# Macaron layer: two ternary feed-forward halves around causal softmax mixing

A Trainium2 kernel in raw Bass, and a series of changes to it. Each change is traced through the code, then its result is given.

The kernel runs 8 batches of 1024 by 256 tokens as a software pipeline: `run_parts` emits a "first" part, a loop of 6 "full" turns, a "last full" part and an "end" part. `steps_of` lays the work of each part out in slots, so that one batch's first feed-forward half (A) and scoring (B) run beside the previous batch's mixing (C) and second feed-forward half (D). Every engine walks the same list of steps and acts on its share: the tensor engine multiplies into PSUM banks, the scalar and Vector engines empty them, Pool normalises and adds residuals, and the sync engine moves batches. Buffers are allocated once and reused, and semaphores, together with each engine's queue order, order the reuse. `Num` carries each semaphore count as a first value plus a growth per loop turn.

## The inputs

The reference program's inputs, by name, type and shape:

~~~text
L0_attn_x: float32 [8, 1024, 256]
L0_attn_W1: float32 [256, 256]
L0_attn_b1: float32 [256]
L0_attn_w2: float32 [1, 256]
L0_attn_b2: float32 [1]
L0_attn_Wc: float32 [256, 512]
L0_attn_bc: float32 [256]
L0_ffn_fast_b: float32 [16, 16]
L0_ffn_w_fc: float32 [1024, 256]
L0_ffn_w_proj: float32 [256, 1024]
L0_ffn_u: float32 [1024, 16]
L0_ffn_v: float32 [16, 256]
L0_ffn_gate: float32 []
~~~

## The kernel

This version passes the check below.

~~~python
from contextlib import ExitStack
import concourse.bass as bass
from concourse import mybir
F32 = mybir.dt.float32
F32R = mybir.dt.float32r
ALU = mybir.AluOpType
ACT = mybir.ActivationFunctionType
AX_X = mybir.AxisListType.X
RMAX = bass.bass_isa.ReduceOp.max
P = 128
B, T, D = 8, 1024, 256
H, R = 1024, 16
KT = D // P
HT = H // P
G = 512
GC = G // P
CH = T // P
EPS = 1e-5
NY = D + 2
LAG = 2
LAST_SLOT = 4 * HT + LAG
GROUP_AT = {0: ("A", 0), HT: ("A", 1), 2 * HT: ("D", 0), 3 * HT: ("D", 1)}
SLOTS = {s: [] for s in range(LAST_SLOT)}
SLOTS[0] += [("stats", "A", 1)]
SLOTS[1] += [("exp", "C", 0)]
SLOTS[3] += [("turn", "A", 1)]
SLOTS[5] += [("z", "A", 1)]
for _c in range(CH):
    SLOTS[2 * _c + 1] += [("mix", "C", _c)]
    SLOTS[2 * _c + 2] += [("sum", "C", _c)]
    if _c < CH - 1:
        SLOTS[2 * _c + 3] += [("carry", "C", _c)]
SLOTS[10] += [("stats", "D", 0)]
SLOTS[11] += [("load", "A", 0), ("stats", "B", 0)]
SLOTS[12] += [("turn", "D", 0)]
SLOTS[14] += [("turn", "B", 0), ("z", "D", 0)]
SLOTS[16] += [("hidden", "B", 0, 0)]
SLOTS[18] += [("hidden", "B", 0, 1), ("stats", "D", 1)]
SLOTS[19] += [("load", "A", 1), ("score", "B", 0), ("stats", "B", 1)]
SLOTS[20] += [("turn", "D", 1)]
SLOTS[22] += [("z", "D", 1)]
SLOTS[23] += [("turn", "B", 1)]
SLOTS[26] += [("stats", "N", 0)]
SLOTS[28] += [("hidden", "B", 1, 0)]
SLOTS[29] += [("turn", "N", 0)]
SLOTS[32] += [("hidden", "B", 1, 1)]
SLOTS[33] += [("z", "N", 0), ("score", "B", 1), ("peak", "B", 0)]
class Num:
    def __init__(self, first, each=0, i=None):
        self.first, self.each, self.i = first, each, i
    def __add__(self, n):
        if isinstance(n, Num):
            return Num(self.first + n.first, self.each + n.each, self.i or n.i)
        return Num(self.first + n, self.each, self.i)
    def __sub__(self, n):
        return self + (-n)
    def __rmul__(self, n):
        return Num(n * self.first, n * self.each, self.i)
    def ring(self, m):
        assert self.each % m == 0
        return self.first % m
    @property
    def value(self):
        return self.first if self.each == 0 else self.first + self.each * self.i
def wait(eng, sem, n):
    if n.each == 0 and n.first <= 0:
        return
    assert n.first >= 0, (sem, n.first)
    eng.wait_ge(sem, n.value)
def wait_apart(eng, passed, *waits):
    if all(n.each == 0 for _, n in waits):
        for sem, n in waits:
            wait(eng, sem, n)
        return
    values = [eng.to_reg(n.value) for _, n in waits]
    eng.wait_ge(*passed)
    for (sem, _), value in zip(waits, values):
        eng.wait_ge(sem, value)
class Step:
    def __init__(self, name, **about):
        self.name = name
        self.__dict__.update(about)
def keeps(part, phase):
    return {"first": phase in "ABN", "full": True, "last full": phase != "N", "end": phase in "CD"}[part]
def steps_of(part, before, i=None, each=None):
    at = {k: Num(v, (each or {}).get(k, 0), i) for k, v in before.items()}
    out = []
    turn_of = {}
    def take(kind, n=1):
        now = at[kind]
        at[kind] = now + n
        return now
    def group_of(phase, half):
        if phase == "N":
            return at["batch group"] + per_batch
        return at["batch group"] + (half if phase == "A" or part == "end" else 2 + half)
    per_batch = {"first": 2, "full": 4, "last full": 4, "end": 2}[part]
    def item():
        return take("item")
    slots = range(-1, LAST_SLOT) if part == "first" else range(LAST_SLOT)
    tiles = {}
    for s0, (phase, half) in GROUP_AT.items():
        if keeps(part, phase):
            for j in range(HT):
                tiles[s0 + j] = (phase, half, j)
    for s in slots:
        todo = SLOTS[s] if s >= 0 else [("load", "F", 0), ("load", "F", 1), ("stats", "F", 0), ("turn", "F", 0), ("z", "F", 0)]
        if s in tiles:
            phase, half, j = tiles[s]
            g = group_of(phase, half)
            out.append(Step("up", group=g, tile=HT * g + j, j=j, item=item()))
        for name, phase, *rest in todo:
            if phase != "F" and not keeps(part, phase):
                continue
            half = rest[0]
            kind = "A" if phase in "NF" else phase
            if name == "load":
                if phase == "F" or keeps(part, "N"):
                    batch = at["a batch"] if phase == "F" else at["a batch"] + 1
                    g = None if phase == "F" else group_of("A", half)
                    out.append(Step("load", half=half, batch=batch, group=g))
            elif name == "stats":
                src = {"A": at["a batch"] + (1 if phase == "N" else 0), "B": None, "D": None}[kind]
                out.append(Step("stats", kind=kind, half=half, prep=take("prep"), batch=src,
                                group=group_of("A", half) if kind == "B" else None,
                                chunks=CH * at["c batch"] + GC * (half + 1)))
            elif name == "turn":
                q = take("turn")
                turn_of[phase, half] = q
                g = None if kind == "B" else (Num(0) if phase == "F" else group_of(phase, half))
                out.append(Step("turn", kind=kind, half=half, prep=q, group=g))
            elif name == "z":
                g = Num(0) if phase == "F" else group_of(phase, half)
                out.append(Step("z", group=g, prep=turn_of[phase, half], item=item()))
            elif name == "hidden":
                e = rest[1]
                out.append(Step("hidden", half=half, e=e, number=2 * (2 * at["a batch"] + half) + e,
                                prep=turn_of["B", half], item=item()))
            elif name == "score":
                out.append(Step("score", half=half, number=2 * at["a batch"] + half, batch=at["a batch"],
                                item=item()))
            elif name == "peak":
                out.append(Step("peak", batch=at["a batch"]))
            elif name == "exp":
                out.append(Step("exp", batch=at["c batch"]))
            else:
                c = rest[0]
                out.append(Step(name, c=c, chunk=CH * at["c batch"] + c, batch=at["c batch"],
                                base=at["batch group"]))
        if s - LAG in tiles:
            phase, half, j = tiles[s - LAG]
            g = group_of(phase, half)
            out.append(Step("down", group=g, tile=HT * g + j, j=j))
            if j == HT - 1:
                out.append(Step("land", kind=phase, half=half, group=g, batch=at["c batch"],
                                mixed=Num(0) if part == "first" else CH * at["c batch"] + GC * (half + 1)))
    for step in out:
        if "item" in step.__dict__:
            step.bank = step.item.ring(2)
    at["batch group"] += per_batch
    at["a batch"] += 1
    if part != "first":
        at["c batch"] += 1
    return out, {k: v.first for k, v in at.items()}
ZERO = {"item": 0, "prep": 0, "turn": 0, "batch group": 0, "a batch": 0, "c batch": 0}
FULL_TURNS = B - 2
def program_parts():
    _, after_first = steps_of("first", ZERO)
    _, after_one = steps_of("full", after_first)
    each = {k: after_one[k] - after_first[k] for k in after_one}
    after_loop = {k: after_first[k] + FULL_TURNS * each[k] for k in each}
    _, after_last = steps_of("last full", after_loop)
    return [("first", ZERO), ("full", after_first), ("last full", after_loop), ("end", after_last)], each
def run_parts(eng, do):
    parts, each = program_parts()
    for part, before in parts:
        if part == "full":
            with eng.Fori(0, FULL_TURNS) as i:
                do(steps_of(part, before, i, each)[0], part)
        else:
            do(steps_of(part, before)[0], part)
def macaron(nc, x, W1, b1, w2, b2, Wc, bc, fast_b, w_fc, w_proj, u, v, gate, out):
    ctx = ExitStack()
    with ctx:
        def sb(name, shape, dt=F32):
            return ctx.enter_context(nc.sbuf_tensor(name, shape, dt))
        def sem(name):
            return ctx.enter_context(nc.semaphore(name))
        fcT = sb("fcT", [P, KT, H], F32R)
        projT = sb("projT", [P, HT, D], F32R)
        U = sb("U", [P, H], F32R)
        V = sb("V", [P, KT, P], F32R)
        W1T = sb("W1T", [P, KT, D])
        WcT = sb("WcT", [P, KT, 2 * D])
        fc_scale = sb("fc_scale", [P, HT])
        proj_row = sb("proj_row", [P, 2, D])
        b1c = sb("b1c", [P, KT])
        w2c = sb("w2c", [P, KT])
        bcb = sb("bcb", [P, D])
        b2b = sb("b2b", [P, 1])
        gateb = sb("gateb", [P, 1])
        ident = sb("ident", [P, P])
        ones = sb("ones", [P, P])
        tri_f = sb("tri_f", [P, P])
        tri = sb("tri", [P, P], F32R)
        rest = sb("rest", [P, P], F32R)
        exponent = sb("exponent", [P, GC])
        fc_in = sb("fc_in", [P, HT, D])
        proj_in = sb("proj_in", [P, KT, H])
        W1_in = sb("W1_in", [P, KT, D])
        Wc_in = sb("Wc_in", [P, KT, 2 * D])
        u_in = sb("u_in", [P, HT, R])
        v_in = sb("v_in", [R, D])
        fbT_in = sb("fbT_in", [R, R])
        fc_sum = sb("fc_sum", [P, HT])
        fc_half = sb("fc_half", [P, HT])
        fc_nhalf = sb("fc_nhalf", [P, HT])
        fc_inv = sb("fc_inv", [P, HT])
        proj_sum = sb("proj_sum", [P, KT])
        proj_half = sb("proj_half", [P, KT])
        proj_nhalf = sb("proj_nhalf", [P, KT])
        proj_wide = sb("proj_wide", [P, KT, P])
        below = sb("below", [P, H])
        us = sb("us", [P, HT, R])
        uh = sb("uh", [P, HT, R], F32R)
        ul = sb("ul", [P, HT, R], F32R)
        u_nat = sb("u_nat", [P, HT, P])
        vf = sb("vf", [P, KT, R])
        vh = sb("vh", [P, KT, R], F32R)
        X0 = [sb(f"X0_{h}", [P, GC, D]) for h in range(2)]
        XA = [sb(f"XA_{h}", [P, GC, D]) for h in range(2)]
        XB = [sb(f"XB_{h}", [P, GC, D]) for h in range(2)]
        XO = [sb(f"XO_{h}", [P, GC, D]) for h in range(2)]
        bn = sb("bn", [P, GC, 6])
        moments = sb("moments", [P, GC, 2])
        var_eps = sb("var_eps", [P, GC])
        rstd = sb("rstd", [P, GC])
        xn = [sb(f"xn{n}", [P, GC, D]) for n in range(2)]
        xh = [sb(f"xh{n}", [P, KT, G], F32R) for n in range(2)]
        xl = [sb(f"xl{n}", [P, KT, G], F32R) for n in range(2)]
        zt = [sb(f"zt{n}", [P, G], F32R) for n in range(2)]
        r = [sb(f"r{n}", [P, G]) for n in range(2)]
        sq = [sb(f"sq{n}", [P, G]) for n in range(2)]
        r2h = [sb(f"r2h{n}", [P, G], F32R) for n in range(4)]
        r2l = [sb(f"r2l{n}", [P, G], F32R) for n in range(4)]
        ffn = [sb(f"ffn{n}", [P, 2, D]) for n in range(2)]
        xnT = sb("xnT", [P, KT, T])
        hT = sb("hT", [P, KT, G])
        s_all = sb("s_all", [P, CH])
        row_max = sb("row_max", [P, 1])
        peak = sb("peak", [P, 1])
        minus_peak = sb("minus_peak", [P, 1])
        e = sb("e", [P, CH])
        yh = sb("yh", [P, CH, NY], F32R)
        yl = sb("yl", [P, CH, NY], F32R)
        own = [sb(f"own{n}", [P, D]) for n in range(2)]
        rden = sb("rden", [P, 1])
        pre = [sb(f"pre{n}", [P, D]) for n in range(2)]
        th = [sb(f"th{n}", [P, D]) for n in range(2)]
        bank = [ctx.enter_context(nc.psum_tensor(f"bank{n}", [P, 512], F32)) for n in range(8)]
        work, acc, turned_bank, mix_bank, sum_bank = bank[0:2], bank[2:4], bank[4:6], bank[6], bank[7]
        w_loaded, x_loaded = sem("w_loaded"), [sem(f"x_loaded{h}") for h in range(2)]
        stored = [sem(f"stored{h}") for h in range(2)]
        const_done, dve_prep, act_prep, pe_prep, pool_prep, copy_prep, vector_chain = (
            sem("const_done"), sem("dve_prep"), sem("act_prep"), sem("pe_prep"), sem("pool_prep"),
            sem("copy_prep"), sem("vector_chain"))
        stats_done, moments_done, var_done, rstd_done, xn_ready = (
            sem("stats_done"), sem("moments_done"), sem("var_done"), sem("rstd_done"), sem("xn_ready"))
        turned, hi_done, turn_taken = sem("turned"), sem("hi_done"), sem("turn_taken")
        z_done, zh_done, zl_done = sem("z_done"), sem("zh_done"), sem("zl_done")
        up_done, relu_done, r2h_done, sq_done, r2l_done = (
            sem("up_done"), sem("relu_done"), sem("r2h_done"), sem("sq_done"), sem("r2l_done"))
        down_done, landed, added = sem("down_done"), sem("landed"), sem("added")
        hid_done, tanh_done, score_done, scored = (
            sem("hid_done"), sem("tanh_done"), sem("score_done"), sem("scored"))
        rowmax_done, peak_done, minus_peak_done = sem("rowmax_done"), sem("peak_done"), sem("minus_peak_done")
        exp_done, eh_done, el_done = sem("exp_done"), sem("eh_done"), sem("el_done")
        mix_done, yh_done, yl_done, own_done = sem("mix_done"), sem("yh_done"), sem("yl_done"), sem("own_done")
        sum_done, rden_done, pre_done, gate_done, x2_ready = (
            sem("sum_done"), sem("rden_done"), sem("pre_done"), sem("gate_done"), sem("x2_ready"))
        block = ctx.enter_context(nc.Block())
        def blocks(n):
            if n < 4:
                k, q = n // 2, n % 2
                return ([fc_in[:, 4 * q + m, k * P:(k + 1) * P] for m in range(4)],
                        fcT[:, k, q * 512:(q + 1) * 512])
            if n < 8:
                q = n - 4
                return ([proj_in[:, m % 2, (2 * q + m // 2) * P:(2 * q + m // 2 + 1) * P] for m in range(4)],
                        projT[:, 2 * q:2 * q + 2, :].rearrange("p a b -> p (a b)"))
            if n < 10:
                q = n - 8
                return ([u_nat[:, 4 * q + m, :] for m in range(4)], U[:, q * 512:(q + 1) * 512])
            if n < 11:
                return ([W1_in[:, m % 2, (m // 2) * P:(m // 2 + 1) * P] for m in range(4)],
                        W1T[:, :, :].rearrange("p a b -> p (a b)"))
            if n < 13:
                k = n - 11
                return ([Wc_in[:, m % 2, (m // 2) * D + k * P:(m // 2) * D + (k + 1) * P] for m in range(4)],
                        WcT[:, k, :])
            return ([proj_wide[:, m % 2, :] for m in range(4)],
                    proj_row[:, :, :].rearrange("p a b -> p (a b)"))
        BLOCKS = 14
        FC_TERN, PROJ_TERN, U_READY, WIDE_READY = 1, 2, 3, 4
        NEEDS = [FC_TERN] * 4 + [PROJ_TERN] * 4 + [U_READY] * 2 + [0] * 3 + [WIDE_READY]
        LOADS = 13
        def work_free(eng, steps_before):
            for s in steps_before:
                if s.name == "up":
                    wait(eng, relu_done, s.tile + 1)
                elif s.name == "z":
                    wait(eng, zl_done, s.group + 1)
                elif s.name == "hidden":
                    wait(eng, tanh_done, s.number + 1)
                else:
                    wait(eng, scored, s.number + 1)
        @block.sync
        def _(sp):
            def do(steps, part):
                for s in steps:
                    if s.name == "load":
                        if s.group is not None:
                            wait(sp, added, 2 * (s.group + 1))
                        sp.dma_start(X0[s.half][:, :, :],
                                     x[s.batch.value, s.half * G:(s.half + 1) * G, :]
                                     .rearrange("(c p) d -> p c d", p=P)).then_inc(x_loaded[s.half], 16)
                    elif s.name == "land" and s.kind == "D":
                        wait(sp, added, 2 * (s.group + 1))
                        sp.dma_start(out[s.batch.value, s.half * G:(s.half + 1) * G, :]
                                     .rearrange("(c p) d -> p c d", p=P),
                                     XO[s.half][:, :, :]).then_inc(stored[s.half], 16)
            run_parts(sp, do)
            for h in range(2):
                sp.wait_ge(stored[h], 16 * B)
        @block.gpsimd
        def _(pool):
            nc.gpsimd.memset(ident[:, :], 0.0).then_inc(pool_prep, 1)
            nc.gpsimd.memset(ones[:, :], 1.0).then_inc(pool_prep, 1)
            nc.gpsimd.memset(exponent[:, :], -0.5).then_inc(pool_prep, 1)
            pool.wait_ge(pool_prep, 3)
            nc.gpsimd.affine_select(out=ident[:, :], in_=ident[:, :], compare_op=ALU.not_equal, fill=1.0,
                                    base=0, pattern=[[-1, P]], channel_multiplier=1).then_inc(const_done, 1)
            nc.gpsimd.affine_select(out=tri_f[:, :], in_=ones[:, :], compare_op=ALU.is_ge, fill=0.0,
                                    base=0, pattern=[[1, P]], channel_multiplier=-1).then_inc(const_done, 1)
            def do(steps, part):
                for s in steps:
                    if s.name == "stats":
                        q, src = s.prep, {"A": X0, "B": XA, "D": XB}[s.kind][s.half]
                        wait_apart(pool, (const_done, 2), (moments_done, q + 1))
                        nc.gpsimd.tensor_scalar(var_eps[:, :], moments[:, :, 1], EPS, None, ALU.add)\
                            .then_inc(var_done, 1)
                        wait(pool, var_done, q + 1)
                        wait(pool, xn_ready, q)
                        nc.gpsimd.tensor_tensor(rstd[:, :], var_eps[:, :], exponent[:, :], ALU.pow)\
                            .then_inc(rstd_done, 1)
                        wait_apart(pool, (const_done, 2), (rstd_done, q + 1), (turned, 2 * (q - 1)))
                        for c in range(GC):
                            ins = nc.gpsimd.tensor_scalar(xn[q.ring(2)][:, c, :], src[:, c, :],
                                                          moments[:, c, 0:1], rstd[:, c:c + 1],
                                                          ALU.subtract, ALU.mult)
                        ins.then_inc(xn_ready, 1)
                    elif s.name == "land":
                        g = s.group
                        src, dst = (X0, XA) if s.kind == "A" else (XB, XO)
                        if s.kind == "A":
                            wait(pool, x2_ready, s.mixed)
                        else:
                            wait(pool, stored[s.half], 16 * s.batch)
                        for h in range(2):
                            wait(pool, landed, 2 * g + h + 1)
                            nc.gpsimd.tensor_tensor(dst[s.half][:, 2 * h:2 * h + 2, :],
                                                    src[s.half][:, 2 * h:2 * h + 2, :],
                                                    ffn[h][:, :, :], ALU.add).then_inc(added, 1)
                    elif s.name == "sum":
                        m = s.chunk
                        half, c = s.c // GC, s.c % GC
                        wait(pool, gate_done, m + 1)
                        if c == 0:
                            wait(pool, added, 2 * s.base)
                        nc.gpsimd.tensor_tensor(XB[half][:, c, :], XA[half][:, c, :], th[s.c % 2][:, :],
                                                ALU.add).then_inc(x2_ready, 1)
                    elif s.name == "peak":
                        wait_apart(pool, (const_done, 2), (rowmax_done, s.batch + 1))
                        nc.gpsimd.partition_all_reduce(peak[:, :], row_max[:, :], P, RMAX).then_inc(peak_done, 1)
                        wait_apart(pool, (const_done, 2), (peak_done, s.batch + 1))
                        nc.gpsimd.tensor_scalar(minus_peak[:, :], peak[:, :], -1.0, None, ALU.mult)\
                            .then_inc(minus_peak_done, 1)
            run_parts(pool, do)
        @block.scalar
        def _(act):
            for dst, src in (
                (fc_in[:, :, :], w_fc.rearrange("(t p) d -> p t d", p=P)),
                (proj_in[:, :, :], w_proj.rearrange("(t p) h -> p t h", p=P)),
                (u_in[:, :, :], u.rearrange("(t p) r -> p t r", p=P)),
                (v_in[:, :], v),
                (fbT_in[:, :], fast_b.rearrange("a b -> b a")),
                (gateb[:, :], gate.partition_broadcast(P)),
                (W1_in[:, :, :], W1.rearrange("(t p) d -> p t d", p=P)),
                (Wc_in[:, :, :], Wc.rearrange("(t p) d -> p t d", p=P)),
                (b1c[:, :], b1.rearrange("(n p) -> p n", p=P)),
                (w2c[:, :], w2.rearrange("a (n p) -> p (a n)", p=P)),
                (bcb[:, :], bc.partition_broadcast(P)),
                (b2b[:, :], b2.partition_broadcast(P)),
            ):
                act.dma_start(dst, src, allow_slow_non_contiguous=True).then_inc(w_loaded, 16)
            for n in range(BLOCKS):
                if n % 2 == 0:
                    act.wait_ge(pe_prep, n + 1)
                    nc.scalar.activation(blocks(n)[1], bank[n % 8][:, :], ACT.Copy).then_inc(act_prep, 1)
            act.wait_ge(pe_prep, BLOCKS + 1)
            act.wait_ge(w_loaded, 16 * (LOADS - 1))
            for k in range(KT):
                last = nc.scalar.activation(vf[:, k, :], bank[6][:, k * R:(k + 1) * R], ACT.Copy,
                                            scale=gateb[:, 0:1])
            last.then_inc(act_prep, 1)
            act.wait_ge(act_prep, BLOCKS // 2 + 1)
            nc.scalar.activation(vh[:, :, :], vf[:, :, :], ACT.Copy).then_inc(act_prep, 1)
            act.wait_ge(dve_prep, 5)
            def do(steps, part):
                for s in steps:
                    if s.name == "turn":
                        for k in range(KT):
                            wait(act, turned, 2 * s.prep + k + 1)
                            if s.kind == "B":
                                nc.scalar.activation(xnT[:, k, s.half * G:(s.half + 1) * G],
                                                     turned_bank[k][:, :], ACT.Copy).then_inc(turn_taken, 1)
                            else:
                                nc.scalar.activation(xh[s.group.ring(2)][:, k, :], turned_bank[k][:, :],
                                                     ACT.Copy).then_inc(hi_done, 1)
                    elif s.name == "z":
                        wait(act, z_done, s.group + 1)
                        nc.scalar.activation(zt[s.group.ring(2)][:, :], work[s.bank][:, :], ACT.Copy)\
                            .then_inc(zh_done, 1)
                    elif s.name == "up":
                        t = s.tile
                        wait(act, up_done, t + 1)
                        if t.each or t.first >= 2:
                            wait(act, sq_done, t - 1)
                        nc.scalar.activation(r[t.ring(2)][:, :], work[s.bank][:, :], ACT.Relu,
                                             scale=fc_scale[:, s.j:s.j + 1]).then_inc(relu_done, 1)
                        if t.each or t.first >= 4:
                            wait(act, down_done, 2 * (t - 3))
                        wait(act, relu_done, t + 1)
                        nc.scalar.activation(r2h[t.ring(4)][:, :], r[t.ring(2)][:, :], ACT.Square)\
                            .then_inc(r2h_done, 1)
                    elif s.name == "hidden":
                        wait(act, hid_done, s.number + 1)
                        nc.scalar.activation(hT[:, s.e, :], work[s.bank][:, :], ACT.Tanh,
                                             bias=b1c[:, s.e:s.e + 1]).then_inc(tanh_done, 1)
                    elif s.name == "exp":
                        b = s.batch
                        wait(act, minus_peak_done, b + 1)
                        wait(act, yl_done, CH * b)
                        nc.scalar.activation(e[:, :], s_all[:, :], ACT.Exp, bias=minus_peak[:, 0:1])\
                            .then_inc(exp_done, 1)
                        wait(act, sum_done, CH * b)
                        wait(act, exp_done, b + 1)
                        nc.scalar.activation(yh[:, :, D:D + 1], e[:, :].rearrange("p (c a) -> p c a", a=1),
                                             ACT.Copy).then_inc(eh_done, 1)
                    elif s.name == "mix":
                        wait(act, mix_done, s.chunk + 1)
                        nc.scalar.activation(yh[:, s.c, 0:D], mix_bank[:, 0:D], ACT.Copy,
                                             scale=e[:, s.c:s.c + 1]).then_inc(yh_done, 1)
                    elif s.name == "sum":
                        m = s.chunk
                        wait(act, pre_done, m + 1)
                        wait(act, x2_ready, m - min(s.c, 1))
                        nc.scalar.activation(th[s.c % 2][:, :], pre[s.c % 2][:, :], ACT.Tanh)\
                            .then_inc(gate_done, 1)
            run_parts(act, do)
        @block.vector
        def _(dve):
            chain = [0]
            def then(ins):
                chain[0] += 1
                ins.then_inc(vector_chain, 1)
                dve.wait_ge(vector_chain, chain[0])
            dve.wait_ge(w_loaded, 16 * (LOADS - 1))
            then(nc.vector.tensor_reduce(fc_sum[:, :], fc_in[:, :, :], AX_X, ALU.add, apply_absolute_value=True))
            then(nc.vector.tensor_scalar(fc_scale[:, :], fc_sum[:, :], 1.0 / D, EPS, ALU.mult, ALU.max))
            nc.vector.tensor_scalar(fc_half[:, :], fc_scale[:, :], 0.5, None, ALU.mult)
            nc.vector.tensor_scalar(fc_nhalf[:, :], fc_scale[:, :], -0.5, None, ALU.mult)
            then(nc.vector.reciprocal(fc_inv[:, :], fc_scale[:, :]))
            for t in range(HT):
                part = below[:, (t % 4) * D:(t % 4 + 1) * D]
                then(nc.vector.tensor_scalar(part, fc_in[:, t, :], fc_nhalf[:, t:t + 1], None, ALU.is_lt))
                last = nc.vector.scalar_tensor_tensor(fc_in[:, t, :], fc_in[:, t, :], fc_half[:, t:t + 1], part,
                                                      ALU.is_gt, ALU.subtract)
            last.then_inc(dve_prep, 1)
            dve.wait_ge(const_done, 2)
            then(nc.vector.tensor_reduce(proj_sum[:, :], proj_in[:, :, :], AX_X, ALU.add, apply_absolute_value=True))
            then(nc.vector.tensor_scalar(proj_sum[:, :], proj_sum[:, :], 1.0 / H, EPS, ALU.mult, ALU.max))
            nc.vector.tensor_scalar(proj_half[:, :], proj_sum[:, :], 0.5, None, ALU.mult)
            then(nc.vector.tensor_scalar(proj_nhalf[:, :], proj_sum[:, :], -0.5, None, ALU.mult))
            for t in range(KT):
                then(nc.vector.tensor_scalar(below[:, :], proj_in[:, t, :], proj_nhalf[:, t:t + 1], None, ALU.is_lt))
                then(nc.vector.scalar_tensor_tensor(proj_in[:, t, :], proj_in[:, t, :], proj_half[:, t:t + 1],
                                                    below[:, :], ALU.is_gt, ALU.subtract))
            nc.vector.tensor_copy(tri[:, :], tri_f[:, :]).then_inc(dve_prep, 1)
            for t in range(HT):
                last = nc.vector.tensor_scalar(us[:, t, :], u_in[:, t, :], fc_inv[:, t:t + 1], None, ALU.mult)
            then(last)
            then(nc.vector.tensor_copy(uh[:, :, :], us[:, :, :]))
            then(nc.vector.tensor_tensor(ul[:, :, :], us[:, :, :], uh[:, :, :].bitcast(F32), ALU.subtract))
            for n in range(P // R):
                last = nc.vector.tensor_copy(u_nat[:, :, n * R:(n + 1) * R], (uh, ul)[n % 2][:, :, :].bitcast(F32))
            last.then_inc(dve_prep, 1)
            for t in range(KT):
                last = nc.vector.tensor_scalar(proj_wide[:, t, :], ones[:, :], proj_half[:, t:t + 1], None, ALU.mult)
            last.then_inc(dve_prep, 1)
            nc.vector.tensor_scalar(rest[:, :], tri_f[:, :], -1.0, 1.0, ALU.mult, ALU.add)
            nc.vector.memset(yh[:, :, D + 1:D + 2].bitcast(F32), 0.0)
            nc.vector.memset(yl[:, :, D + 1:D + 2].bitcast(F32), 0.0)
            for n in range(BLOCKS):
                if n % 2 == 1:
                    dve.wait_ge(pe_prep, n + 1)
                    nc.vector.tensor_copy(blocks(n)[1], bank[n % 8][:, :]).then_inc(copy_prep, 1)
            dve.wait_ge(act_prep, BLOCKS // 2 + 2)
            for n in range(P // R):
                if n // 2 % 2 == 0:
                    last = nc.vector.tensor_copy(V[:, :, n * R:(n + 1) * R], vh[:, :, :].bitcast(F32))
                else:
                    last = nc.vector.tensor_tensor(V[:, :, n * R:(n + 1) * R], vf[:, :, :],
                                                   vh[:, :, :].bitcast(F32), ALU.subtract)
            last.then_inc(dve_prep, 1)
            def do(steps, part):
                for s in steps:
                    if s.name == "stats":
                        q, src = s.prep, {"A": X0, "B": XA, "D": XB}[s.kind][s.half]
                        if s.kind == "A":
                            wait(dve, x_loaded[s.half], 16 * (s.batch + 1))
                        elif s.kind == "B":
                            wait(dve, added, 2 * (s.group + 1))
                        else:
                            wait(dve, x2_ready, s.chunks)
                        wait(dve, moments_done, q)
                        for c in range(GC):
                            last = nc.vector.bn_stats(bn[:, c, :], src[:, c, :])
                        last.then_inc(stats_done, 1)
                        wait(dve, xn_ready, q)
                        wait_apart(dve, (const_done, 2), (stats_done, q + 1))
                        for c in range(GC):
                            last = nc.vector.bn_aggr(moments[:, c, :], bn[:, c, :])
                        last.then_inc(moments_done, 1)
                    elif s.name == "turn" and s.kind != "B":
                        g = s.group
                        for k in range(KT):
                            wait(dve, hi_done, 2 * g + k + 1)
                            nc.vector.tensor_tensor(xl[g.ring(2)][:, k, :], turned_bank[k][:, :],
                                                    xh[g.ring(2)][:, k, :].bitcast(F32), ALU.subtract)\
                                .then_inc(turn_taken, 1)
                    elif s.name == "z":
                        low = zt[s.group.ring(2)][P // 2:P, :]
                        wait(dve, zh_done, s.group + 1)
                        nc.vector.tensor_tensor(low, work[s.bank][P // 2:P, :], low.bitcast(F32), ALU.subtract)\
                            .then_inc(zl_done, 1)
                    elif s.name == "up":
                        t = s.tile
                        wait(dve, relu_done, t + 1)
                        nc.vector.tensor_tensor(sq[t.ring(2)][:, :], r[t.ring(2)][:, :], r[t.ring(2)][:, :],
                                                ALU.mult).then_inc(sq_done, 1)
                        wait(dve, r2h_done, t + 1)
                        wait(dve, sq_done, t + 1)
                        nc.vector.tensor_tensor(r2l[t.ring(4)][:, :], sq[t.ring(2)][:, :],
                                                r2h[t.ring(4)][:, :].bitcast(F32), ALU.subtract)\
                            .then_inc(r2l_done, 1)
                    elif s.name == "land":
                        g = s.group
                        for h in range(2):
                            wait(dve, down_done, 2 * (HT * g + HT - 1) + h + 1)
                            if g.each or g.first >= 1:
                                wait(dve, added, 2 * g + h - 1)
                            nc.vector.tensor_tensor(ffn[h][:, :, :],
                                                    acc[h][:, :].rearrange("p (c d) -> p c d", c=2),
                                                    proj_row[:, :, :], ALU.mult).then_inc(landed, 1)
                    elif s.name == "score":
                        wait(dve, score_done, s.number + 1)
                        wait(dve, exp_done, s.batch)
                        nc.vector.tensor_scalar(s_all[:, s.half * GC:(s.half + 1) * GC], work[s.bank][:, 0:GC],
                                                b2b[:, 0:1], None, ALU.add).then_inc(scored, 1)
                    elif s.name == "peak":
                        wait(dve, scored, 2 * (s.batch + 1))
                        nc.vector.reduce_max(row_max[:, :], s_all[:, :], AX_X).then_inc(rowmax_done, 1)
                    elif s.name == "exp":
                        wait(dve, eh_done, s.batch + 1)
                        nc.vector.tensor_tensor(yl[:, :, D:D + 1], e[:, :].rearrange("p (c a) -> p c a", a=1),
                                                yh[:, :, D:D + 1].bitcast(F32), ALU.subtract).then_inc(el_done, 1)
                    elif s.name == "mix":
                        m, c = s.chunk, s.c
                        wait(dve, yh_done, m + 1)
                        nc.vector.scalar_tensor_tensor(yl[:, c, 0:D], mix_bank[:, 0:D], e[:, c:c + 1],
                                                       yh[:, c, 0:D].bitcast(F32), ALU.mult, ALU.subtract)\
                            .then_inc(yl_done, 1)
                        nc.vector.tensor_tensor(own[c % 2][:, :], mix_bank[:, D:2 * D], bcb[:, :], ALU.add)\
                            .then_inc(own_done, 1)
                    elif s.name == "sum":
                        m, c = s.chunk, s.c
                        wait(dve, sum_done, m + 1)
                        wait(dve, pre_done, m)
                        nc.vector.reciprocal(rden[:, :], sum_bank[:, D:D + 1]).then_inc(rden_done, 1)
                        wait(dve, gate_done, m - min(c, 1))
                        wait(dve, own_done, m + 1)
                        wait(dve, rden_done, m + 1)
                        nc.vector.scalar_tensor_tensor(pre[c % 2][:, :], sum_bank[:, 0:D], rden[:, 0:1],
                                                       own[c % 2][:, :], ALU.mult, ALU.add).then_inc(pre_done, 1)
            run_parts(dve, do)
        @block.tensor
        def _(pe):
            pe.wait_ge(w_loaded, 16 * (LOADS - 1))
            pe.wait_ge(const_done, 2)
            for n in range(BLOCKS):
                if NEEDS[n]:
                    pe.wait_ge(dve_prep, NEEDS[n])
                if n >= 8:
                    pe.wait_ge(*((act_prep, (n - 8) // 2 + 1) if n % 2 == 0 else (copy_prep, (n - 8) // 2 + 1)))
                for m, src in enumerate(blocks(n)[0]):
                    last = nc.tensor.transpose(bank[n % 8][:, m * P:(m + 1) * P], src, ident[:, :])
                last.then_inc(pe_prep, 1)
            pe.wait_ge(act_prep, BLOCKS // 2)
            pe.wait_ge(copy_prep, BLOCKS // 2)
            for k in range(KT):
                last = nc.tensor.matmul(bank[6][:, k * R:(k + 1) * R], v_in[:, k * P:(k + 1) * P], fbT_in[:, :],
                                        start=(k == 0), stop=True, skip_group_check=True)
            last.then_inc(pe_prep, 1)
            pe.wait_ge(dve_prep, 5)
            def do(steps, part):
                items = [s for s in steps if "bank" in s.__dict__]
                def claim(s):
                    at = items.index(s)
                    if at >= 2:
                        work_free(pe, [items[at - 2]])
                    elif part != "first":
                        wait(pe, scored, 2 * s_batch)
                        wait(pe, tanh_done, 4 * s_batch)
                        if part == "full" or part == "last full":
                            wait(pe, zl_done, s_group + 1)
                head = next(s for s in steps if s.name in ("exp", "up", "z"))
                exps = [s for s in steps if s.name == "exp"]
                s_batch = exps[0].batch + 1 if exps else None
                ups = [s for s in steps if s.name == "up"]
                s_group = ups[0].group if ups else None
                for s in steps:
                    if s.name == "turn":
                        q = s.prep
                        wait(pe, xn_ready, q + 1)
                        wait(pe, turn_taken, 2 * q)
                        for k in range(KT):
                            for c in range(GC):
                                last = nc.tensor.transpose(turned_bank[k][:, c * P:(c + 1) * P],
                                                           xn[q.ring(2)][:, c, k * P:(k + 1) * P], ident[:, :])
                            last.then_inc(turned, 1)
                    elif s.name == "z":
                        n = s.group.ring(2)
                        wait(pe, turn_taken, 2 * (s.prep + 1))
                        claim(s)
                        for k in range(KT):
                            for x_half in (xh, xl):
                                last = nc.tensor.matmul(work[s.bank][:, :], V[:, k, :], x_half[n][:, k, :],
                                                        start=(k == 0 and x_half is xh),
                                                        stop=(k == KT - 1 and x_half is xl))
                        last.then_inc(z_done, 1)
                    elif s.name == "up":
                        n = s.group.ring(2)
                        cols = slice(s.j * P, (s.j + 1) * P)
                        claim(s)
                        for k in range(KT):
                            for x_half in (xh, xl):
                                nc.tensor.matmul(work[s.bank][:, :], fcT[:, k, cols], x_half[n][:, k, :],
                                                 start=(k == 0 and x_half is xh), stop=False)
                        if s.j == 0:
                            wait(pe, zl_done, s.group + 1)
                        nc.tensor.matmul(work[s.bank][:, :], U[:, cols], zt[n][:, :], start=False, stop=True)\
                            .then_inc(up_done, 1)
                    elif s.name == "down":
                        t, g = s.tile, s.group
                        wait(pe, r2l_done, t + 1)
                        if s.j == 0:
                            wait(pe, landed, 2 * g)
                        for c in range(GC):
                            for half in (r2h, r2l):
                                last = nc.tensor.matmul(acc[c // 2][:, (c % 2) * D:(c % 2 + 1) * D],
                                                        half[t.ring(4)][:, c * P:(c + 1) * P], projT[:, s.j, :],
                                                        start=(s.j == 0 and c % 2 == 0 and half is r2h),
                                                        stop=(s.j == HT - 1 and half is r2l),
                                                        skip_group_check=True)
                            if c % 2 == 1:
                                last.then_inc(down_done, 1)
                    elif s.name == "hidden":
                        wait(pe, turn_taken, 2 * (s.prep + 1))
                        claim(s)
                        for k in range(KT):
                            last = nc.tensor.matmul(work[s.bank][:, :], W1T[:, k, s.e * P:(s.e + 1) * P],
                                                    xnT[:, k, s.half * G:(s.half + 1) * G],
                                                    start=(k == 0), stop=(k == KT - 1))
                        last.then_inc(hid_done, 1)
                    elif s.name == "score":
                        wait(pe, tanh_done, 2 * (s.number + 1))
                        claim(s)
                        for c in range(GC):
                            for k in range(KT):
                                last = nc.tensor.matmul(work[s.bank][:, c:c + 1], hT[:, k, c * P:(c + 1) * P],
                                                        w2c[:, k:k + 1], start=(c == 0 and k == 0),
                                                        stop=(k == KT - 1), skip_group_check=True)
                        last.then_inc(score_done, 1)
                    elif s.name == "mix":
                        wait(pe, own_done, s.chunk)
                        for k in range(KT):
                            last = nc.tensor.matmul(mix_bank[:, :], xnT[:, k, s.c * P:(s.c + 1) * P], WcT[:, k, :],
                                                    start=(k == 0), stop=(k == KT - 1))
                        last.then_inc(mix_done, 1)
                    elif s.name == "sum":
                        wait(pe, yl_done, s.chunk + 1)
                        if s.c == 0:
                            wait(pe, el_done, s.batch + 1)
                            wait(pe, pre_done, s.chunk)
                        for half in (yh, yl):
                            last = nc.tensor.matmul(sum_bank[:, 0:NY], tri[:, :], half[:, s.c, :],
                                                    start=(s.c == 0 and half is yh), stop=(half is yl),
                                                    skip_group_check=True)
                        last.then_inc(sum_done, 1)
                    elif s.name == "carry":
                        wait(pe, pre_done, s.chunk + 1)
                        for half in (yh, yl):
                            nc.tensor.matmul(sum_bank[:, 0:NY], rest[:, :], half[:, s.c, :], start=False,
                                             stop=(half is yl), skip_group_check=True)
            run_parts(pe, do)
_INS = ['L0_attn_x', 'L0_attn_W1', 'L0_attn_b1', 'L0_attn_w2', 'L0_attn_b2', 'L0_attn_Wc', 'L0_attn_bc',
        'L0_ffn_fast_b', 'L0_ffn_w_fc', 'L0_ffn_w_proj', 'L0_ffn_u', 'L0_ffn_v', 'L0_ffn_gate']
def kernel(**inputs):
    import numpy as _np
    import concourse.bacc as _bacc
    from concourse import mybir as _mybir
    from concourse.bass_utils import run_bass_kernel_spmd as _run
    nc = _bacc.Bacc("TRN2", target_bir_lowering=False, num_devices=1)
    arrays, args = {}, []
    for name in _INS:
        a = _np.ascontiguousarray(inputs[name])
        if a.ndim == 0:
            a = a.reshape(1)
        arrays[f"in_{name}_dram"] = a
        args.append(nc.dram_tensor(f"in_{name}_dram", a.shape, _mybir.dt.from_np(a.dtype), kind="ExternalInput").ap())
    args.append(nc.dram_tensor("out_0_dram", (B, T, D), _mybir.dt.float32, kind="ExternalOutput").ap())
    macaron(nc, *args)
    r = _run(nc, [arrays], core_ids=[0])
    return r.results[0]["out_0_dram"]
~~~

## The check

Each version is built for the chip and then run in the instruction-level simulator with its race detector on. The run must end, and the outputs must be finite and agree with the reference within bounds. A version can fail by a data race (a PSUM bank conflict among them), a semaphore race, a deadlock, NaN or inf, wrong values, a read of memory that it has not written, or a refusal by the build. The simulator fills memory that was never written with NaN and refuses most reads of bytes that still belong to an earlier tile.

## Change 1, to the kernel above

~~~diff
--- before.py
+++ after.py
@@ -67,14 +67,12 @@
         return
     assert n.first >= 0, (sem, n.first)
     eng.wait_ge(sem, n.value)
-def wait_apart(eng, passed, *waits):
-    if all(n.each == 0 for _, n in waits):
-        for sem, n in waits:
-            wait(eng, sem, n)
-        return
-    values = [eng.to_reg(n.value) for _, n in waits]
-    eng.wait_ge(*passed)
-    for (sem, _), value in zip(waits, values):
+def wait_apart(eng, sem, n, passed):
+    if n.each == 0:
+        wait(eng, sem, n)
+    else:
+        value = eng.snap(n.value)
+        eng.wait_ge(*passed)
         eng.wait_ge(sem, value)
 class Step:
     def __init__(self, name, **about):
@@ -346,14 +344,15 @@
                 for s in steps:
                     if s.name == "stats":
                         q, src = s.prep, {"A": X0, "B": XA, "D": XB}[s.kind][s.half]
-                        wait_apart(pool, (const_done, 2), (moments_done, q + 1))
+                        wait_apart(pool, moments_done, q + 1, (const_done, 2))
                         nc.gpsimd.tensor_scalar(var_eps[:, :], moments[:, :, 1], EPS, None, ALU.add)\
                             .then_inc(var_done, 1)
                         wait(pool, var_done, q + 1)
-                        wait(pool, xn_ready, q)
                         nc.gpsimd.tensor_tensor(rstd[:, :], var_eps[:, :], exponent[:, :], ALU.pow)\
                             .then_inc(rstd_done, 1)
-                        wait_apart(pool, (const_done, 2), (rstd_done, q + 1), (turned, 2 * (q - 1)))
+                        if q.each or q.first >= 2:
+                            wait(pool, turned, 2 * (q - 1))
+                        wait_apart(pool, rstd_done, q + 1, (const_done, 2))
                         for c in range(GC):
                             ins = nc.gpsimd.tensor_scalar(xn[q.ring(2)][:, c, :], src[:, c, :],
                                                           moments[:, c, 0:1], rstd[:, c:c + 1],
@@ -375,14 +374,12 @@
                         m = s.chunk
                         half, c = s.c // GC, s.c % GC
                         wait(pool, gate_done, m + 1)
-                        if c == 0:
-                            wait(pool, added, 2 * s.base)
                         nc.gpsimd.tensor_tensor(XB[half][:, c, :], XA[half][:, c, :], th[s.c % 2][:, :],
                                                 ALU.add).then_inc(x2_ready, 1)
                     elif s.name == "peak":
-                        wait_apart(pool, (const_done, 2), (rowmax_done, s.batch + 1))
+                        wait_apart(pool, rowmax_done, s.batch + 1, (const_done, 2))
                         nc.gpsimd.partition_all_reduce(peak[:, :], row_max[:, :], P, RMAX).then_inc(peak_done, 1)
-                        wait_apart(pool, (const_done, 2), (peak_done, s.batch + 1))
+                        wait_apart(pool, peak_done, s.batch + 1, (const_done, 2))
                         nc.gpsimd.tensor_scalar(minus_peak[:, :], peak[:, :], -1.0, None, ALU.mult)\
                             .then_inc(minus_peak_done, 1)
             run_parts(pool, do)
@@ -505,6 +502,7 @@
             for n in range(P // R):
                 last = nc.vector.tensor_copy(u_nat[:, :, n * R:(n + 1) * R], (uh, ul)[n % 2][:, :, :].bitcast(F32))
             last.then_inc(dve_prep, 1)
+            dve.wait_ge(const_done, 2)
             for t in range(KT):
                 last = nc.vector.tensor_scalar(proj_wide[:, t, :], ones[:, :], proj_half[:, t:t + 1], None, ALU.mult)
             last.then_inc(dve_prep, 1)
@@ -538,7 +536,7 @@
                             last = nc.vector.bn_stats(bn[:, c, :], src[:, c, :])
                         last.then_inc(stats_done, 1)
                         wait(dve, xn_ready, q)
-                        wait_apart(dve, (const_done, 2), (stats_done, q + 1))
+                        wait_apart(dve, stats_done, q + 1, (const_done, 2))
                         for c in range(GC):
                             last = nc.vector.bn_aggr(moments[:, c, :], bn[:, c, :])
                         last.then_inc(moments_done, 1)
@@ -596,7 +594,6 @@
                     elif s.name == "sum":
                         m, c = s.chunk, s.c
                         wait(dve, sum_done, m + 1)
-                        wait(dve, pre_done, m)
                         nc.vector.reciprocal(rden[:, :], sum_bank[:, D:D + 1]).then_inc(rden_done, 1)
                         wait(dve, gate_done, m - min(c, 1))
                         wait(dve, own_done, m + 1)
~~~

The change rewrites `wait_apart` for one semaphore with `eng.snap`, drops direct waits on `xn_ready`, `added` and `pre_done`, guards the `turned` wait, and adds a `const_done` wait on the Vector engine. Two things are to be checked: whether the remaining waits order each overwrite of `rstd` and `rden` after its last read, and whether `XA` holds the landed sums when the "sum" step reads it.

Pool's four `xn` writes of prep `q - 1` read `rstd` last, and the fourth raises `xn_ready` to `q`. `wait(dve, xn_ready, q)` still precedes the `bn_aggr` that raises `moments_done` to `q + 1`, and Pool waits for that count before writing `rstd`. `rden` is last read by the chunk `m - 1` instruction that raises `pre_done` to `m`. The tensor engine waits for that count in "carry" of chunk `m - 1`, one slot ahead of "sum", or at `s.c == 0` through `wait(pe, pre_done, s.chunk)`. So `sum_done` at `m + 1` covers `rden`.

`XA` lands at slots 9 and 17. The Vector "stats" of phase B, at slots 11 and 19, wait for `added` at `2 * (s.group + 1)`, both halves. "sum" comes one part later behind `gate_done`, which follows the Vector engine's `pre_done`, so `XA` holds the landed sums.

The dropped `added` wait also guarded `XB`. The Vector "land" of D 1 waits until D 0 is added, which frees half 0. Half 1 starts at chunk 4, whose tanh waited for chunk 2's `x2_ready`, queued on Pool behind D 1's landing.

Verdict: it passes the check.

Result: the version passed the check.

## Change 2, to the kernel above

This one passes the check and is taken as given; a later change starts from it.

~~~diff
--- before.py
+++ after.py
@@ -23,6 +23,7 @@
 SLOTS = {s: [] for s in range(LAST_SLOT)}
 SLOTS[0] += [("stats", "A", 1)]
 SLOTS[1] += [("exp", "C", 0)]
+SLOTS[2] += [("norm", "A", 1)]
 SLOTS[3] += [("turn", "A", 1)]
 SLOTS[5] += [("z", "A", 1)]
 for _c in range(CH):
@@ -31,16 +32,19 @@
     if _c < CH - 1:
         SLOTS[2 * _c + 3] += [("carry", "C", _c)]
 SLOTS[10] += [("stats", "D", 0)]
-SLOTS[11] += [("load", "A", 0), ("stats", "B", 0)]
+SLOTS[11] += [("load", "A", 0), ("norm", "D", 0), ("stats", "B", 0)]
 SLOTS[12] += [("turn", "D", 0)]
+SLOTS[13] += [("norm", "B", 0)]
 SLOTS[14] += [("turn", "B", 0), ("z", "D", 0)]
 SLOTS[16] += [("hidden", "B", 0, 0)]
 SLOTS[18] += [("hidden", "B", 0, 1), ("stats", "D", 1)]
-SLOTS[19] += [("load", "A", 1), ("score", "B", 0), ("stats", "B", 1)]
+SLOTS[19] += [("load", "A", 1), ("score", "B", 0), ("norm", "D", 1), ("stats", "B", 1)]
 SLOTS[20] += [("turn", "D", 1)]
+SLOTS[21] += [("norm", "B", 1)]
 SLOTS[22] += [("z", "D", 1)]
 SLOTS[23] += [("turn", "B", 1)]
 SLOTS[26] += [("stats", "N", 0)]
+SLOTS[27] += [("norm", "N", 0)]
 SLOTS[28] += [("hidden", "B", 1, 0)]
 SLOTS[29] += [("turn", "N", 0)]
 SLOTS[32] += [("hidden", "B", 1, 1)]
@@ -162,7 +166,7 @@
     if part != "first":
         at["c batch"] += 1
     return out, {k: v.first for k, v in at.items()}
-ZERO = {"item": 0, "prep": 0, "turn": 0, "batch group": 0, "a batch": 0, "c batch": 0}
+ZERO = {"item": 0, "prep": 0, "norm": 0, "turn": 0, "batch group": 0, "a batch": 0, "c batch": 0}
 FULL_TURNS = B - 2
 def program_parts():
     _, after_first = steps_of("first", ZERO)
@@ -186,6 +190,10 @@
             return ctx.enter_context(nc.sbuf_tensor(name, shape, dt))
         def sem(name):
             return ctx.enter_context(nc.semaphore(name))
+        counting = []
+        def count(name):
+            counting.append(sem(name))
+            return counting[-1]
         fcT = sb("fcT", [P, KT, H], F32R)
         projT = sb("projT", [P, HT, D], F32R)
         U = sb("U", [P, H], F32R)
~~~

## Change 3, to the kernel above

~~~diff
--- before.py
+++ after.py
@@ -508,6 +508,7 @@
             for t in range(KT):
                 last = nc.vector.tensor_scalar(proj_wide[:, t, :], ones[:, :], proj_half[:, t:t + 1], None, ALU.mult)
             last.then_inc(dve_prep, 1)
+            nc.vector.tensor_copy(tri[:, :], tri_f[:, :])
             nc.vector.tensor_scalar(rest[:, :], tri_f[:, :], -1.0, 1.0, ALU.mult, ALU.add)
             nc.vector.memset(yh[:, :, D + 1:D + 2].bitcast(F32), 0.0)
             nc.vector.memset(yl[:, :, D + 1:D + 2].bitcast(F32), 0.0)
@@ -533,7 +534,6 @@
                             wait(dve, added, 2 * (s.group + 1))
                         else:
                             wait(dve, x2_ready, s.chunks)
-                        wait(dve, moments_done, q)
                         for c in range(GC):
                             last = nc.vector.bn_stats(bn[:, c, :], src[:, c, :])
                         last.then_inc(stats_done, 1)
~~~

The change writes `tri` a second time from `tri_f` later in the Vector setup, and removes the `moments_done` wait in front of `bn_stats`. Two things are to be checked: whether the second write of `tri` is complete before the first matmul that reads it, and whether every `bn_aggr` has read `bn` before the next `bn_stats` overwrites it.

`tri` is first written behind the ternarization of `proj_in`, and the chained `us`, `uh` and `ul` writes after it wait on `vector_chain`, so that write is finished before the second copy. The second copy has no `then_inc`, so `dve_prep` still ends at 5, on the last `V` write behind it in the in-order Vector queue. The tensor engine passes `pe.wait_ge(dve_prep, 5)` before its first step, so `tri` holds.

In the "first" part the preps are F 0, A 1, B 0, B 1 and N 0, `q` from 0 to 4, all through the one `bn`. In front of preps 1 and 2 stand `hi_done` waits, and in front of prep 3 `score_done`; each depends on the preceding `bn_aggr`.

After the `bn_aggr` of B 1 at slot 19 the Vector engine has no step until slot 26: the last landing is at slot 17, and the turn of B 1 belongs to the scalar engine. "stats" of N 0 then waits only for `x_loaded[0]` at 32. That load, in slot 11, waits for `added` at 2, a count reached before prep 3 begins. The new `bn_stats` overwrites `bn` with no semaphore showing that prep 3's `bn_aggr` has read it.

Verdict: it fails with a data race.

Result: the version failed with a data race.

~~~text
RaceCondition: Single-core race (core 0)
WRITE(bn) without proper synchronization with prior op READ(bn) which is DVE instruction #141, but this WRITE is only synchronized with DVE instructions through #140.
Prior Instruction I-1830 : DVE BNStatsAggregate wait:S[stats_done]>=4 out=[dt.float32@moments_set:[[8, 128], [1, 2]]] in=[dt.float32@bn_set:[[24, 128], [1, 6]]] 
Current Instruction I-1835 : DVE BNStats wait:S[x_loaded0]>=32 out=[dt.float32@bn_set:[[24, 128], [1, 6]]] in=[dt.float32@X0_0_set:[[1024, 128], [1, 256]]] 
~~~

## Change 4, on top of change 2

~~~diff
--- before.py
+++ after.py
@@ -9,6 +9,7 @@
 RMAX = bass.bass_isa.ReduceOp.max
 P = 128
 B, T, D = 8, 1024, 256
+PRIMED = 1
 H, R = 1024, 16
 KT = D // P
 HT = H // P
@@ -70,13 +71,13 @@
     if n.each == 0 and n.first <= 0:
         return
     assert n.first >= 0, (sem, n.first)
-    eng.wait_ge(sem, n.value)
+    eng.wait_ge(sem, (n + PRIMED).value)
 def wait_apart(eng, passed, *waits):
     if all(n.each == 0 for _, n in waits):
         for sem, n in waits:
             wait(eng, sem, n)
         return
-    values = [eng.to_reg(n.value) for _, n in waits]
+    values = [eng.to_reg((n + PRIMED).value) for _, n in waits]
     eng.wait_ge(*passed)
     for (sem, _), value in zip(waits, values):
         eng.wait_ge(sem, value)
@@ -108,7 +109,7 @@
             for j in range(HT):
                 tiles[s0 + j] = (phase, half, j)
     for s in slots:
-        todo = SLOTS[s] if s >= 0 else [("load", "F", 0), ("load", "F", 1), ("stats", "F", 0), ("turn", "F", 0), ("z", "F", 0)]
+        todo = SLOTS[s] if s >= 0 else [("load", "F", 0), ("load", "F", 1), ("stats", "F", 0), ("norm", "F", 0), ("turn", "F", 0), ("z", "F", 0)]
         if s in tiles:
             phase, half, j = tiles[s]
             g = group_of(phase, half)
@@ -123,6 +124,8 @@
                     batch = at["a batch"] if phase == "F" else at["a batch"] + 1
                     g = None if phase == "F" else group_of("A", half)
                     out.append(Step("load", half=half, batch=batch, group=g))
+            elif name == "norm":
+                out.append(Step("norm", kind=kind, half=half, prep=take("norm")))
             elif name == "stats":
                 src = {"A": at["a batch"] + (1 if phase == "N" else 0), "B": None, "D": None}[kind]
                 out.append(Step("stats", kind=kind, half=half, prep=take("prep"), batch=src,
@@ -267,25 +270,25 @@
         th = [sb(f"th{n}", [P, D]) for n in range(2)]
         bank = [ctx.enter_context(nc.psum_tensor(f"bank{n}", [P, 512], F32)) for n in range(8)]
         work, acc, turned_bank, mix_bank, sum_bank = bank[0:2], bank[2:4], bank[4:6], bank[6], bank[7]
-        w_loaded, x_loaded = sem("w_loaded"), [sem(f"x_loaded{h}") for h in range(2)]
-        stored = [sem(f"stored{h}") for h in range(2)]
+        w_loaded, x_loaded = sem("w_loaded"), [count(f"x_loaded{h}") for h in range(2)]
+        stored = [count(f"stored{h}") for h in range(2)]
         const_done, dve_prep, act_prep, pe_prep, pool_prep, copy_prep, vector_chain = (
             sem("const_done"), sem("dve_prep"), sem("act_prep"), sem("pe_prep"), sem("pool_prep"),
             sem("copy_prep"), sem("vector_chain"))
         stats_done, moments_done, var_done, rstd_done, xn_ready = (
-            sem("stats_done"), sem("moments_done"), sem("var_done"), sem("rstd_done"), sem("xn_ready"))
-        turned, hi_done, turn_taken = sem("turned"), sem("hi_done"), sem("turn_taken")
-        z_done, zh_done, zl_done = sem("z_done"), sem("zh_done"), sem("zl_done")
+            count("stats_done"), count("moments_done"), count("var_done"), count("rstd_done"), count("xn_ready"))
+        turned, hi_done, turn_taken = count("turned"), count("hi_done"), count("turn_taken")
+        z_done, zh_done, zl_done = count("z_done"), count("zh_done"), count("zl_done")
         up_done, relu_done, r2h_done, sq_done, r2l_done = (
-            sem("up_done"), sem("relu_done"), sem("r2h_done"), sem("sq_done"), sem("r2l_done"))
-        down_done, landed, added = sem("down_done"), sem("landed"), sem("added")
+            count("up_done"), count("relu_done"), count("r2h_done"), count("sq_done"), count("r2l_done"))
+        down_done, landed, added = count("down_done"), count("landed"), count("added")
         hid_done, tanh_done, score_done, scored = (
-            sem("hid_done"), sem("tanh_done"), sem("score_done"), sem("scored"))
-        rowmax_done, peak_done, minus_peak_done = sem("rowmax_done"), sem("peak_done"), sem("minus_peak_done")
-        exp_done, eh_done, el_done = sem("exp_done"), sem("eh_done"), sem("el_done")
-        mix_done, yh_done, yl_done, own_done = sem("mix_done"), sem("yh_done"), sem("yl_done"), sem("own_done")
+            count("hid_done"), count("tanh_done"), count("score_done"), count("scored"))
+        rowmax_done, peak_done, minus_peak_done = count("rowmax_done"), count("peak_done"), count("minus_peak_done")
+        exp_done, eh_done, el_done = count("exp_done"), count("eh_done"), count("el_done")
+        mix_done, yh_done, yl_done, own_done = count("mix_done"), count("yh_done"), count("yl_done"), count("own_done")
         sum_done, rden_done, pre_done, gate_done, x2_ready = (
-            sem("sum_done"), sem("rden_done"), sem("pre_done"), sem("gate_done"), sem("x2_ready"))
+            count("sum_done"), count("rden_done"), count("pre_done"), count("gate_done"), count("x2_ready"))
         block = ctx.enter_context(nc.Block())
         def blocks(n):
             if n < 4:
@@ -337,9 +340,11 @@
                         sp.dma_start(out[s.batch.value, s.half * G:(s.half + 1) * G, :]
                                      .rearrange("(c p) d -> p c d", p=P),
                                      XO[s.half][:, :, :]).then_inc(stored[s.half], 16)
+            for counted in counting:
+                sp.sem_inc(counted, PRIMED)
             run_parts(sp, do)
             for h in range(2):
-                sp.wait_ge(stored[h], 16 * B)
+                wait(sp, stored[h], Num(16 * B))
         @block.gpsimd
         def _(pool):
             nc.gpsimd.memset(ident[:, :], 0.0).then_inc(pool_prep, 1)
~~~

The change has the sync engine add `PRIMED` to every semaphore made by `count`, raises the waits in `wait` and `wait_apart` to match, and emits "norm" steps. Two things are to be checked: whether `x_loaded` and `stored` may hold a nonzero count when their first DMA uses them, and whether each priming increment is ordered with the owning engine's increments and the waits.

`x_loaded` and `stored` stand in `counting` once each, so `sp.sem_inc(counted, PRIMED)` adds 1 ahead of their first `dma_start` on the same queue. The Trainium skill's DMA page asks for 0 at first use and multiples of 16, and the offset departs from that wording. The counting that the page describes survives: a transfer adds 16, and only all 16 show landed data. A wait for n transfers now asks for 16n + 1, of which SP supplies 1. Reloads wait on `added`, and `XO` is refilled only behind `stored`, so two transfers never share a count. The final wait is 129 = 8 × 16 + 1.

The 42 primed semaphores are waited on only through `wait` and `wait_apart`, which both add 1. The eight made by `sem`, `const_done` among them, keep raw `wait_ge` with the old numbers. All the priming stands ahead of SP's first load, and every other engine's counted increments follow the Vector engine's first "stats", which waits for that load, so a passed `n + 1` contains the priming 1 and at least n of the owner's. The priming loop waits for nothing, so no wait starves.

The "norm" steps take a counter of their own, and no engine branches on that name.

Verdict: it passes the check.

Result: the version passed the check.

## Change 5, on top of change 1

~~~diff
--- before.py
+++ after.py
@@ -71,7 +71,7 @@
     if n.each == 0:
         wait(eng, sem, n)
     else:
-        value = eng.snap(n.value)
+        value = eng.to_reg(n.value)
         eng.wait_ge(*passed)
         eng.wait_ge(sem, value)
 class Step:
@@ -143,15 +143,13 @@
                 out.append(Step("exp", batch=at["c batch"]))
             else:
                 c = rest[0]
-                out.append(Step(name, c=c, chunk=CH * at["c batch"] + c, batch=at["c batch"],
-                                base=at["batch group"]))
+                out.append(Step(name, c=c, chunk=CH * at["c batch"] + c, batch=at["c batch"]))
         if s - LAG in tiles:
             phase, half, j = tiles[s - LAG]
             g = group_of(phase, half)
             out.append(Step("down", group=g, tile=HT * g + j, j=j))
             if j == HT - 1:
-                out.append(Step("land", kind=phase, half=half, group=g, batch=at["c batch"],
-                                mixed=Num(0) if part == "first" else CH * at["c batch"] + GC * (half + 1)))
+                out.append(Step("land", kind=phase, half=half, group=g, batch=at["c batch"]))
     for step in out:
         if "item" in step.__dict__:
             step.bank = step.item.ring(2)
@@ -361,9 +359,7 @@
                     elif s.name == "land":
                         g = s.group
                         src, dst = (X0, XA) if s.kind == "A" else (XB, XO)
-                        if s.kind == "A":
-                            wait(pool, x2_ready, s.mixed)
-                        else:
+                        if s.kind == "D":
                             wait(pool, stored[s.half], 16 * s.batch)
                         for h in range(2):
                             wait(pool, landed, 2 * g + h + 1)
@@ -484,16 +480,15 @@
                 last = nc.vector.scalar_tensor_tensor(fc_in[:, t, :], fc_in[:, t, :], fc_half[:, t:t + 1], part,
                                                       ALU.is_gt, ALU.subtract)
             last.then_inc(dve_prep, 1)
-            dve.wait_ge(const_done, 2)
             then(nc.vector.tensor_reduce(proj_sum[:, :], proj_in[:, :, :], AX_X, ALU.add, apply_absolute_value=True))
             then(nc.vector.tensor_scalar(proj_sum[:, :], proj_sum[:, :], 1.0 / H, EPS, ALU.mult, ALU.max))
             nc.vector.tensor_scalar(proj_half[:, :], proj_sum[:, :], 0.5, None, ALU.mult)
             then(nc.vector.tensor_scalar(proj_nhalf[:, :], proj_sum[:, :], -0.5, None, ALU.mult))
             for t in range(KT):
                 then(nc.vector.tensor_scalar(below[:, :], proj_in[:, t, :], proj_nhalf[:, t:t + 1], None, ALU.is_lt))
-                then(nc.vector.scalar_tensor_tensor(proj_in[:, t, :], proj_in[:, t, :], proj_half[:, t:t + 1],
-                                                    below[:, :], ALU.is_gt, ALU.subtract))
-            nc.vector.tensor_copy(tri[:, :], tri_f[:, :]).then_inc(dve_prep, 1)
+                last = nc.vector.scalar_tensor_tensor(proj_in[:, t, :], proj_in[:, t, :], proj_half[:, t:t + 1],
+                                                      below[:, :], ALU.is_gt, ALU.subtract)
+            last.then_inc(dve_prep, 1)
             for t in range(HT):
                 last = nc.vector.tensor_scalar(us[:, t, :], u_in[:, t, :], fc_inv[:, t:t + 1], None, ALU.mult)
             then(last)
@@ -506,6 +501,7 @@
             for t in range(KT):
                 last = nc.vector.tensor_scalar(proj_wide[:, t, :], ones[:, :], proj_half[:, t:t + 1], None, ALU.mult)
             last.then_inc(dve_prep, 1)
+            nc.vector.tensor_copy(tri[:, :], tri_f[:, :])
             nc.vector.tensor_scalar(rest[:, :], tri_f[:, :], -1.0, 1.0, ALU.mult, ALU.add)
             nc.vector.memset(yh[:, :, D + 1:D + 2].bitcast(F32), 0.0)
             nc.vector.memset(yl[:, :, D + 1:D + 2].bitcast(F32), 0.0)
@@ -531,7 +527,6 @@
                             wait(dve, added, 2 * (s.group + 1))
                         else:
                             wait(dve, x2_ready, s.chunks)
-                        wait(dve, moments_done, q)
                         for c in range(GC):
                             last = nc.vector.bn_stats(bn[:, c, :], src[:, c, :])
                         last.then_inc(stats_done, 1)
~~~

The change uses `to_reg` in `wait_apart`, drops waits on `x2_ready`, `moments_done` and an early `const_done`, unchains the ternarization of `proj_in`, and moves the copy into `tri`. Two things are to be checked: whether `below` is fully read by `scalar_tensor_tensor` before the next `tensor_scalar` overwrites it, and whether every "sum" read of `XA` precedes the "land" write that replaces it.

In the `fc_in` loop each tile writes one quarter of `below`, chosen by `t % 4`, so chained writes of three other tiles stand between a read and its overwrite. In the `proj_in` loop both trips write all of `below[:, :]` with a `then(...)` and read it in `scalar_tensor_tensor`. That read is now `last = ...`, and only trip 1's receives the increment after the loop. The `vector_chain` wait inside trip 0 covers trip 0's `tensor_scalar` and nothing later. Trip 1's `tensor_scalar` therefore overwrites `below` with no wait on trip 0's read. The Trainium skill's VectorE page says the pipeline drain between two instructions is no data fence, and the race detector does not take queue order in place of the semaphore.

`XA` is a second fault. "land" of A 0 at slot 9 rewrites rows 2 and 3 behind `landed` alone, while the newest `x2_ready` wait it inherits covers chunks 0 and 1. The dropped `moments_done` wait likewise leaves `bn` open between B 1 and N 0. Both lie in the step lists, which the tensor engine starts only at `dve_prep` 5, behind this setup loop, so `below` is met first.

Verdict: it fails with a data race.

Result: the version failed with a data race.

~~~text
RaceCondition: Single-core race (core 0)
WRITE(below) without proper synchronization with prior op READ(below) which is DVE instruction #27, but this WRITE is only synchronized with DVE instructions through #26.
Prior Instruction I-1600 : DVE TensorScalarPtr wait:S[vector_chain]>=15 out=[dt.float32@proj_in_set:[[2048, 128], [1, 1024]]] in=[dt.float32@proj_in_set:[[2048, 128], [1, 1024]], dt.float32@proj_half_set:[[2, 128], [1, 1]], dt.float32@below_set:[[1024, 128], [1, 1024]]] op0=AluOpType.is_gt reverse0=False op1=AluOpType.subtract reverse1=False apply_transpose=False is_tensor_scalar_addr=False is_scalar_tensor_tensor=True is_tensor_tensor_scan=False negate_second_output=False 
[cut]
~~~
